# A change to a kernel

A Trainium2 kernel in raw Bass. Each change is traced through the code before it is run; then its result is given, and at the end why.

## The inputs

From the reference program:

~~~python
kernel_name = 'mk_gnn_preln_d2_gnn_r64_387b68'
~~~

The reference program's inputs, by name, type and shape:

~~~text
x: float32 [100000, 64]
src: int32 [25000]
dst: int32 [25000]
edge_attr_64: float32 [25000, 64]
L0_gnn_WQ: float32 [2, 64, 64]
L0_gnn_WK: float32 [2, 64, 64]
L0_gnn_WE: float32 [2, 64, 64]
L0_gnn_WV: float32 [2, 64, 64]
L0_gnn_WO: float32 [2, 64, 64]
L0_gnn_bO: float32 [2, 64]
L0_gnn_ln1_g: float32 [2, 64]
L0_gnn_ln1_b: float32 [2, 64]
L0_gnn_W1: float32 [2, 64, 128]
L0_gnn_b1: float32 [2, 128]
L0_gnn_W2: float32 [2, 128, 64]
L0_gnn_b2: float32 [2, 64]
L0_gnn_ln2_g: float32 [2, 64]
L0_gnn_ln2_b: float32 [2, 64]
L1_gnn_qk_w: float32 [64, 64]
L1_gnn_qk_b: float32 [64]
L1_gnn_v_w: float32 [64, 64]
L1_gnn_v_b: float32 [64]
L1_gnn_o_w: float32 [64, 64]
L1_gnn_o_b: float32 [64]
L1_gnn_ln_g: float32 [64]
L1_gnn_ln_b: float32 [64]
~~~

## The kernel

This version passes the check below. Parts that the changes do not touch are left out, as marked.

~~~python
import concourse.bass as bass
from concourse import mybir
from contextlib import ExitStack
N, D, E = 100000, 64, 25000
HEADS = (4, 4, 1)
GP = 8
ROWS = 128 * GP
UNITS = -(-N // ROWS)
TAIL = (N - (UNITS - 1) * ROWS) // GP
EP, ET = 125, 200
EUNITS = ET // GP
PW = D + 4
EPS, ZEPS = 1e-5, 1e-6
LN_EXP_SET = 6
FAR = 1 << 20
PHASES = [(kind, layer) for layer in range(3) for kind in ("dense", "edge", "fix")]
RAW = [(k, l) for k, l in PHASES if l != 1 and k != "fix"]
def units(phase):
    return UNITS if phase[0] == "dense" else EUNITS
class Count:
    def __init__(self, sem, phases):
        self.sem, self.base, at = sem, {}, 2
        for ph in PHASES:
            self.base[ph] = at
            at += units(ph) if ph in phases else 0
    def done(self, ph, u):
        return self.sem, self.base[ph] + u.n + 1
    def before(self, ph, u, back=2):
        return self.sem, self.base[ph] + u.n + 1 - back
class Slots:
    def __init__(self, sems, phases):
        self.sems, self.base, at = sems, {}, [0, 0]
        for ph in PHASES:
# ... lines 34 to 36 left out
    def done(self, ph, u):
        return self.sems[u.slot], self.base[ph][u.slot] + 16 * (u.turn + 1)
    def before(self, ph, u):
        return self.sems[u.slot], self.base[ph][u.slot] + 16 * u.turn
class Unit:
    def __init__(self, pair, off):
        self.n, self.slot, self.turn = 2 * pair + off, off % 2, pair + off // 2
def periods(eng, count, lo, hi, body):
    def written(u):
        body(lambda k: [Unit(0, u + k)] if 0 <= u + k < count else [])
    first = -(lo // 2) if lo < 0 else 0
    end = max(first, (count - hi) // 2)
    for u in range(-hi, 2 * first):
        written(u)
    if end - first > 1:
        with eng.Fori(first, end) as i:
            for s in range(2):
                body(lambda k, s=s: [Unit(i, s + k)])
    else:
        end = first
    for u in range(2 * end, count - lo):
        written(u)
def build(nc, x, src, dst, edge_attr, WQ, WK, WE, WV, WO, bO, ln1_g, ln1_b, W1, b1, W2, b2, ln2_g, ln2_b,
          qk_w, qk_b, v_w, v_b, o_w, o_b, ln_g, ln_b, out):
    f32, i32 = mybir.dt.float32, mybir.dt.int32
    ALU, ACT, AX = mybir.AluOpType, mybir.ActivationFunctionType, mybir.AxisListType
    ctx = ExitStack()
    with ctx:
        ctx.enter_context(nc.allow_non_contiguous_dma(reason="columns of biases, and single edges"))
        def sb(name, shape, dt=f32):
            return ctx.enter_context(nc.sbuf_tensor(name, shape, dt))
        def pb(name, shape):
            return ctx.enter_context(nc.psum_tensor(name, shape, f32))
        def sem(name):
            return ctx.enter_context(nc.semaphore(name))
        def dram(name, shape):
            return nc.dram_tensor(name, shape, f32)
        normed1 = dram("normed1", [N, D])
# ... lines 75 to 81 stand in the diff
        center = sb("center", [128, 128])
# ... lines 83 to 92 stand in the diff
        w_1 = [sb(f"w_1{l}", [128, 128]) for l in range(2)]
        w_2 = [sb(f"w_2{l}", [128, 64]) for l in range(2)]
        wtmp = sb("wtmp", [64, 3, 128])
        wsum = sb("wsum", [128, 8])
        vec = sb("vec", [128, 32])
        names = {}
        CENTRED = {"bO0": "cb0", "in1": "cb1", "ob": "cb2", "obf": "cbf", "y0": "zb0", "y1": "zb1"}
        def col(name):
            k = names.setdefault(name, len(names))
            return vec[:, k:k + 1]
# ... lines 103 to 107 left out
        dst_f = sb("dst_f", [128, ET])
        shift_f = sb("shift_f", [128, ET])
# ... lines 110 to 115 stand in the diff
        through = sb("through", [128, PW])
        throughT = sb("throughT", [PW, 128])
        carryT = sb("carryT", [PW, 136])
        carry = sb("carry", [128, PW])
        X = sb("X", [128, 2, 2 * GP, D])
        XM = sb("XM", [128, 2, 2 * GP, D])
        SQ0 = sb("SQ0", [128, 2, 2 * GP, D])
        N0 = sb("N0", [128, 2, 2 * GP, D])
        HT = sb("HT", [128, 2, 2, 4, 128])
# ... lines 125 to 129 left out
        ZT = sb("ZT", [128, 2, 4, 128])
# ... lines 131 to 134 left out
        gain_row = sb("gain_row", [128, D])
        shift_row = sb("shift_row", [128, D])
# ... lines 137 to 152 stand in the diff
        st0 = sb("st0", [128, 2, 4, 2 * GP])
        st2 = sb("st2", [128, 2, 4, GP])
        GB = sb("GB", [128, 2, 2 * GP, D])
        IB = sb("IB", [128, 2, 2 * GP], i32)
        banks = pb("banks", [128, 8, 512])
        psT = [banks[:, h, :] for h in range(2)]
        psC = [banks[:, 2 + h, :] for h in range(2)]
# ... lines 160 to 167 stand in the diff
        EDGE = [("edge", l) for l in range(3)]
        FIX = [("fix", l) for l in range(3)]
        UPD = DENSE + FIX
# ... lines 171 to 177 stand in the diff
            return c
        xsum = count("dve", "xsum", RAW)
        xm = count("dve", "xm", RAW)
        sq0 = count("act", "sq0", RAW)
        ss0 = count("dve", "ss0", RAW)
        lg0 = count("act", "lg0", RAW)
        r0 = count("act", "r0", RAW)
        n0 = count("dve", "n0", RAW)
        tp1 = count("pe", "tp1", UPD)
        ht = count("dve", "ht", UPD)
# ... lines 188 to 210 left out
        att = count("dve", "att", FIX)
        tpa = count("pe", "tpa", FIX)
        attT = count("act", "attT", FIX)
        tpe = count("pe", "tpe", EDGE)
# ... lines 215 to 231 stand in the diff
        ld_x = slots("ld_x", RAW)
        ld_n = slots("ld_n", [p for p in PHASES if p not in RAW])
        ld_r = slots("ld_r", BACK)
        ld_ea = slots("ld_ea", EDGE[:2])
        ld_s = slots("ld_s", FIX)
        st_out = slots("st_out", DENSE)
# ... lines 238 to 244 stand in the diff
        phase_end = sem("phase_end")
        w_loaded, w_ready, ones_set, prep = sem("w_loaded"), sem("w_ready"), sem("ones_set"), sem("prep")
# ... lines 247 to 249 left out
        c_turn, c_scan, c_back, c_ready = sem("c_turn"), sem("c_scan"), sem("c_back"), sem("c_ready")
# ... lines 251 to 256 left out
        def barrier(eng, ph):
            eng.drain().then_inc(phase_end, 1)
            eng.wait_ge(phase_end, 5 * (PHASES.index(ph) + 1))
        wide = {ph: (2 if ph[0] == "edge" else 1) * GP for ph in PHASES}
        def w(eng, what):
            eng.wait_ge(*what)
        vectors = []
# ... lines 264 to 270 stand in the diff
            col(f"fb{l}")
            col(f"y{l}")
# ... lines 273 to 279 stand in the diff
            sp.wait_ge(ones_set, 1)
            sp.dma_start(src_i[0:EP, :], src.rearrange("(p t) -> p t", t=ET)).then_inc(e_loaded, 16)
            sp.dma_start(dst_i[0:EP, :], dst.rearrange("(p t) -> p t", t=ET)).then_inc(e_loaded, 16)
            grid = dst.rearrange("(p t) -> p t", t=ET)
            sp.dma_start(prev_i[1:EP, :], grid[0:EP - 1, ET - 1:ET]).then_inc(e_loaded, 16)
            sp.dma_start(next_i[0:EP - 1, :], grid[1:EP, 0:1]).then_inc(e_loaded, 16)
            n_w = 0
            def load(to, what):
                nonlocal n_w
                n_w += 1
                sp.dma_start(to, what).then_inc(w_loaded, 16)
            for name, v in vectors:
                for q in range(2):
                    load(col(name)[64 * q:64 * q + 64, :], v.rearrange("(p a) -> p a", a=1))
            for l in range(2):
# ... lines 295 to 302 stand in the diff
                    load(w_1[l][p, :], W1[l])
                load(w_2[l][:, :], W2[l])
# ... lines 305 to 314 stand in the diff
            def node_rows(t, n, parts=slice(0, 128)):
# ... lines 316 to 319 left out
            def load_x(ph, u):
                p, h = part(ph, u), u.slot
                w(sp, xm.before(ph, u))
                if ph[0] == "dense":
                    sp.dma_start(X[p, h, 0:GP, :], node_rows(table[ph[1]], u.n, p)).then_inc(ld_x.sems[h], 16)
                else:
                    sp.dma_start(X[:, h, :, :], ends[ph[1]][u.n, :, :, :]).then_inc(ld_x.sems[h], 16)
# ... lines 327 to 361 left out
            def update(ph):
                end = -1 if ph in FFN else 0
                def body(at):
                    if ph in RAW:
                        for u in at(5):
                            load_x(ph, u)
                    else:
                        for u in at(4):
                            load_n(ph, u)
                    if ph in FIX:
                        for u in at(5):
                            load_s(ph, u)
                    if ph in DENSE:
                        for u in at(end):
                            store_rows(ph, u)
                    if ph in BACK:
                        for u in at(end + 2):
                            load_r(ph, u)
                return body
# ... lines 381 to 402 stand in the diff
                    if ph in phases:
                        for h in range(2):
                            w(sp, slot.done(ph, Unit((u + 1 - h) // 2 - 1, h)))
                barrier(sp, ph)
            sp.wait_ge(prep, 4)
            for ph in PHASES:
# ... lines 409 to 414 stand in the diff
                               base=0, pattern=[[-1, 128]], channel_multiplier=1).then_inc(pool_set, 1)
            pool.wait_ge(idx_ready, 1)
            pool.drain().then_inc(prep, 1)
            def hold(sem_, value):
                pool.wait_ge(sem_, value)
                pool.sem_inc(passed, 1)
            def gather(l):
                before = l * EUNITS
                def fetch(u, h, k):
                    if l or not (isinstance(k, int) and k == 0):
                        hold(ends_out[h], 16 * (k + l * ((EUNITS + 1 - h) // 2)))
                    pool.tensor_copy(IB[:, h, :], gidx[:, bass.ds(u, 1), :].rearrange("p a k -> p (a k)")).then_inc(idx_copied, 1)
# ... lines 427 to 445 left out
            def scatter(ph):
                def one(i, h):
                    n, u = 2 * i + h, Unit(i, h)
                    hold(sc_out.sems[h], GP * sc_out.base[ph][h] + 16 * GP * i)
                    pool.tensor_copy(IB[:, h, 0:GP], sidx[:, bass.ds(n * GP, GP)]).then_inc(idx_copied, 1)
                    hold(idx_copied, idx_base[0] + n + 1)
                    hold(*last(ph).done(ph, u))
                    for g in range(GP):
                        pool.indirect_dma_start(out=result[ph[1]][:, :],
                                                out_offset=bass.IndirectOffsetOnAxis(ap=IB[:, h, g:g + 1], axis=0),
                                                in_=leaving(ph)[:, h, g, :], in_offset=None,
                                                bounds_check=N - 1, oob_is_err=False).then_inc(sc_out.sems[h], 16)
                with pool.Fori(0, EUNITS // 2) as i:
                    one(i, 0)
                    one(i, 1)
                one(EUNITS // 2, 0)
# ... lines 462 to 471 stand in the diff
        @block.scalar
        def _(act):
            act.add_instruction(mybir.InstLoadActFuncSet(name=nc.get_next_instruction_name(), act_func_set_id=LN_EXP_SET, engine=mybir.EngineType.Activation))
            for c in owner["act"]:
                act.sem_inc(c.sem, 2)
            act.drain().then_inc(prep, 1)
            act.wait_ge(prep, 4)
            def square0(ph, u):
                g = wide[ph]
                w(act, xm.done(ph, u))
                act.activation(SQ0[:, u.slot, 0:g, :], XM[:, u.slot, 0:g, :], ACT.Square).then_inc(sq0.sem, 1)
            def rstd(ph, u, st, g, ss, lg, r):
                h = u.slot
                w(act, ss.done(ph, u))
                act.activation(st[:, h, 2, 0:g], st[:, h, 1, 0:g], ACT.Ln, bias=eps_col, scale=1.0 / D).then_inc(lg.sem, 1)
                w(act, lg.done(ph, u))
                act.activation(st[:, h, 3, 0:g], st[:, h, 2, 0:g], ACT.Exp, scale=-0.5).then_inc(r.sem, 1)
# ... lines 489 to 501 left out
            def turned_out(ph, u):
                h = u.slot
                to = ZT[:, h, :, :].rearrange("p j n -> p (j n)")
# ... lines 505 to 518 left out
            def update(ph):
                end = -1 if ph in FFN else 0
                def body(at):
                    for u in at(end):
                        turned_out(ph, u)
                    for u in at(1):
                        square1(ph, u)
                    if ph in FFN:
                        for u in at(-1):
                            square2(ph, u)
                    if ph in RAW:
                        for u in at(2):
                            rstd(ph, u, st0, GP, ss0, lg0, r0)
                    if ph in FFN:
                        for u in at(0):
                            hidden(ph, u)
                        for u in at(-1):
                            rstd(ph, u, st2, GP, ss2, lg2, r2)
                    for u in at(1):
                        rstd1(ph, u)
                    if ph in FIX:
                        for u in at(2):
                            att_turned(ph, u)
                    if ph in RAW:
                        for u in at(3):
                            square0(ph, u)
                return body
# ... lines 546 to 582 stand in the diff
        @block.vector
        def _(dve):
            for c in owner["dve"]:
                dve.sem_inc(c.sem, 2)
# ... lines 587 to 591 left out
            def chain(ins):
                step(ins)
                dve.wait_ge(ones_set, done[0])
            for t in (dst_i, src_i):
                dve.memset(t[:, :], FAR if t is dst_i else 0)
            dve.memset(prev_i[:, :], -1)
# ... lines 598 to 612 stand in the diff
            dve.memset(center[0:64, 0:64], -1.0 / D)
            dve.memset(center[64:128, 64:128], -1.0 / D)
            dve.wait_ge(pool_set, 2)
            chain(dve.drain())
            dve.tensor_scalar(out=mean[:, :], in0=center[:, :], scalar1=-1.0, scalar2=None, op0=ALU.mult)
            chain(dve.drain())
# ... lines 619 to 623 left out
            chain(dve.drain())
            chain(dve.tensor_tensor(out=cont[:, :], in0=dst_f[:, :], in1=shift_f[:, :], op=ALU.is_equal))
            chain(dve.tensor_tensor_scan(out=head[:, :], data0=cont[:, :], data1=zero_f[:, :], initial=1.0,
# ... lines 627 to 635 stand in the diff
            dve.tensor_copy(sidx[:, :], far_f[:, :])
# ... lines 637 to 639 left out
            dve.drain().then_inc(idx_ready, 1)
            dve.wait_ge(w_loaded, 16 * N_W)
# ... lines 642 to 649 stand in the diff
            for l in range(2):
                dve.tensor_tensor(out=col(f"y{l}"), in0=col(f"s1{l}"), in1=col(f"b2{l}"), op=ALU.add)
# ... lines 652 to 681 left out
            dve.drain().then_inc(prep, 1)
            dve.wait_ge(prep, 4)
            def front_a(ph, u):
                g, h = wide[ph], u.slot
# ... lines 686 to 691 stand in the diff
            def squares0(ph, u):
                g, h = wide[ph], u.slot
                w(dve, sq0.done(ph, u))
                dve.tensor_reduce(out=st0[:, h, 1, 0:g], in_=SQ0[:, h, 0:g, :], axis=AX.X, op=ALU.add).then_inc(ss0.sem, 1)
# ... lines 696 to 710 stand in the diff
                if ph not in FFN:
                    w(dve, zt.before(ph, u))
                dve.scalar_tensor_tensor(out=NT[:, h, :], in0=psC[h], scalar=shift1(ph), in1=R1[:, h, :],
                                         op0=ALU.add, op1=ALU.mult).then_inc(n1.sem, 1)
# ... lines 715 to 719 left out
            def squares2(ph, u):
                w(dve, sq2.done(ph, u))
                dve.tensor_reduce(out=st2[:, u.slot, 1, :], in_=SQ2[:, u.slot, :, :], axis=AX.X, op=ALU.add).then_inc(ss2.sem, 1)
# ... lines 723 to 730 left out
            def residual(ph, u):
                h = u.slot
                w(dve, ld_r.done(ph, u))
                if ph in P1:
# ... lines 735 to 737 left out
                    dve.tensor_tensor(out=XS[:, :, :], in0=X2[:, h, :, :],
                                      in1=shift_row[:, :].unsqueeze(1).to_broadcast([128, GP, D]), op=ALU.add).then_inc(xs.sem, 1)
                    w(dve, xs.done(ph, u))
                    free_out(ph, u)
                    ins = dve.tensor_tensor(out=OUT[:, h, :, :], in0=NG[:, :, :], in1=XS[:, :, :], op=ALU.add)
                else:
                    w(dve, tz.done(ph, u))
                    free_out(ph, u)
                    ins = dve.tensor_tensor(out=OUT[:, h, :, :], in0=rows8(psN), in1=X2[:, h, :, :], op=ALU.add)
                ins.then_inc(res.sem, 1)
            def attention(ph, u):
                h, hh = u.slot, HEADS[ph[1]]
                dve.tensor_copy(CB[:, h, :], head[:, bass.ds(u.n * GP, GP)]).then_inc(fb.sem, 1)
# ... lines 751 to 770 stand in the diff
                        for u in at(2):
                            squares0(ph, u)
# ... lines 773 to 796 left out
                return body
# ... lines 798 to 861 stand in the diff
                dve.wait_ge(c_turn, l + 1)
                dve.tensor_tensor_scan(out=carryT[0:D + hh, 1:129], data0=throughT[0:D + hh, :],
                                       data1=banks[0:D + hh, 0, 0:128], initial=0.0, op0=ALU.mult, op1=ALU.add
                                       ).then_inc(c_scan, 1)
                dve.wait_ge(c_back, l + 1)
                dve.tensor_copy(carry[:, 0:D + hh], banks[:, 1, 0:D + hh]).then_inc(c_ready, 1)
                dve.wait_ge(c_ready, l + 1)
            for ph in PHASES:
# ... lines 870 to 876 stand in the diff
        @block.tensor
        def _(pe):
            for c in owner["pe"]:
                pe.sem_inc(c.sem, 2)
            pe.wait_ge(w_loaded, 16 * N_W)
            pe.wait_ge(pool_set, 2)
            pe.wait_ge(idx_ready, 1)
            for k in range(3):
                pe.transpose(banks[:, k, 0:64], wtmp[:, k, :], ident[0:64, 0:64]).then_inc(w_turned, 1)
# ... lines 886 to 905 left out
            def flat(buf, h):
                return buf[:, h, :, :].rearrange("p j n -> p (j n)")
# ... lines 908 to 944 left out
            def update(ph):
                def body(at):
                    for u in at(1):
                        centred(ph, u)
                    if ph in FFN:
                        for u in at(-1):
                            to_rows(ph, u)
                        for u in at(0):
                            hidden(ph, u)
                    else:
                        for u in at(0):
                            to_rows(ph, u)
                    for u in at(1):
                        variance(ph, u)
                    for u in at(2):
                        tp_in(ph, u)
                        if ph in FIX:
                            tp_att(ph, u)
                    if ph in FFN:
                        for u in at(0):
                            net_out(ph, u)
# ... lines 966 to 972 stand in the diff
                    ins = turn(psX[1], N0, h, GP)
                    if l < 2:
# ... lines 975 to 1016 stand in the diff
_INS = ['x', 'src', 'dst', 'edge_attr_64', 'L0_gnn_WQ', 'L0_gnn_WK', 'L0_gnn_WE', 'L0_gnn_WV', 'L0_gnn_WO', 'L0_gnn_bO',
# ... lines 1018 to 1034 left out
~~~

## The check

Each version is built for the chip and then run in the instruction-level simulator with its race detector on. The run must end, and the outputs must be finite and agree with the reference within bounds. A version can fail by a data race, a semaphore race, a deadlock, NaN or inf, wrong values, a read of memory that it has not written, or a refusal by the build. The simulator fills memory that was never written with NaN and refuses most reads of bytes that still belong to an earlier tile.

## Change 1, to the kernel above

~~~diff
--- before.py
+++ after.py
@@ -75,7 +75,7 @@
         x1 = dram("x1", [N, D])
         ends = [dram(f"ends{l}", [EUNITS, 128, 2 * GP, D]) for l in range(3)]
         targets = [dram(f"targets{l}", [EUNITS, 128, GP, D]) for l in range(3)]
-        sums = [dram(f"sums{l}", [EUNITS, 128, GP, PW]) for l in range(3)]
+        sums = [dram(f"sums{l}", [EUNITS, 128, PW, GP]) for l in range(3)]
         table = [x, normed1, x1]
         result = [normed1, x1, out]
         ident = sb("ident", [128, 128])
@@ -83,10 +83,9 @@
         mean = sb("mean", [128, 128])
         center_in = sb("center_in", [128, 128])
         center_1 = [sb(f"center_1{l}", [128, 128]) for l in range(2)]
-        first_row = sb("first_row", [128, 128])
-        bias_kv = sb("bias_kv", [128, 4, 128])
-        bias_q = sb("bias_q", [128, 8, 64])
-        w_kv = [sb(f"w_kv{l}", [128, 128]) for l in range(3)]
+        heads = [sb(f"heads{k}", [128, 2 * n]) for k, n in enumerate((4, 1))]
+        w_k = [sb(f"w_k{l}", [128, 128]) for l in range(2)]
+        w_v = [sb(f"w_v{l}", [128, 128]) for l in range(3)]
         w_q = [sb(f"w_q{l}", [128, 128]) for l in range(3)]
         w_e = [sb(f"w_e{l}", [128, 128]) for l in range(2)]
         w_o = [sb(f"w_o{l}", [128, 128]) for l in range(3)]
@@ -110,6 +109,7 @@
         far_f = sb("far_f", [128, ET])
         zero_f = sb("zero_f", [128, ET])
         cont = sb("cont", [128, ET])
+        inner = sb("inner", [128, ET])
         head = sb("head", [128, ET])
         gidx = sb("gidx", [128, EUNITS, 2 * GP], i32)
         sidx = sb("sidx", [128, ET], i32)
@@ -137,16 +137,17 @@
         OUT = sb("OUT", [128, 2, GP, D])
         X2 = sb("X2", [128, 2, GP, D])
         EA = sb("EA", [128, 2, GP, D])
-        EAT = sb("EAT", [128, 4, 128])
-        QS = sb("QS", [128, GP, D])
-        PR = sb("PR", [128, GP, D])
-        PR2 = sb("PR2", [128, GP, D])
-        SC = sb("SC", [128, 2, GP * 4])
-        PAY = sb("PAY", [128, 2, GP, PW])
-        S = sb("S", [128, 2, GP, PW])
-        SIN = sb("SIN", [128, 2, GP, PW])
-        T = sb("T", [128, 2, GP, PW])
-        ZR = sb("ZR", [128, 2, 2, GP * 4])
+        EAT = sb("EAT", [128, 2, 4, 128])
+        QS = sb("QS", [128, 512])
+        PR = sb("PR", [128, 512])
+        PR2 = sb("PR2", [128, 512])
+        SC = sb("SC", [128, GP * 4])
+        PAY = sb("PAY", [128, 2, PW, GP])
+        FL = sb("FL", [128, 2, PW, GP])
+        S = sb("S", [128, 2, PW, GP])
+        SIN = sb("SIN", [128, 2, PW, GP])
+        T = sb("T", [128, 2, PW, GP])
+        ZR = sb("ZR", [128, 2, 2, 4, GP])
         ATT = sb("ATT", [128, 2, GP, D])
         ATTT = sb("ATTT", [128, 2, 4, 128])
         CB = sb("CB", [128, 2, GP])
@@ -160,8 +161,8 @@
         psH = [banks[:, 4 + q, :] for q in range(2)]
         psZ, psN = banks[:, 6, :], banks[:, 7, :]
         psX = [banks[:, k, :] for k in range(3)]
-        psKV = banks[:, 3:5, :].rearrange("p q (j c) -> p j q c", c=128)
-        psQ, psE = banks[:, 5, :], banks[:, 6, :]
+        psQ, psK, psE, psV = (banks[:, k, :] for k in range(3, 7))
+        psS = banks[:, 7, 0:GP * 4]
         def rows8(ap):
             return ap.rearrange("p (g d) -> p g d", d=D)
         DENSE = [("dense", l) for l in range(3)]
@@ -171,7 +172,7 @@
         FFN = [p for p in UPD if p[1] < 2]
         BACK = [p for p in UPD if p[1] > 0]
         P1 = [p for p in UPD if p[1] == 1]
-        owner = {"dve": [], "act": [], "pe": []}
+        owner = {"dve": [], "act": [], "pe": [], "pool": []}
         def count(eng, name, phases):
             c = Count(sem(name), phases)
             owner[eng].append(c)
@@ -215,17 +216,19 @@
         hs = count("act", "hs", EDGE)
         hd = count("act", "hd", EDGE)
         ea = count("act", "ea", EDGE[:2])
-        pq = count("pe", "pq", EDGE)
-        pkv = count("pe", "pkv", EDGE)
+        mq = count("pe", "mq", EDGE)
+        mk = count("pe", "mk", EDGE)
+        me = count("pe", "me", EDGE[:2])
+        mv = count("pe", "mv", EDGE)
         qs = count("act", "qs", EDGE)
         pr = count("dve", "pr", EDGE)
         pr2 = count("dve", "pr2", EDGE[:2])
-        sc = count("dve", "sc", EDGE)
+        sc = count("pe", "sc", EDGE)
         cl = count("dve", "cl", EDGE)
-        cl2 = count("dve", "cl2", EDGE)
         ex = count("act", "ex", EDGE)
+        fl = count("pool", "fl", EDGE)
         pv = count("dve", "pv", EDGE)
-        cb = count("dve", "cb", EDGE)
+        on = count("dve", "on", EDGE)
         sw = count("dve", "sw", EDGE)
         def slots(name, phases):
             return Slots([sem(f"{name}{h}") for h in range(2)], phases)
@@ -238,7 +241,6 @@
         st_n = slots("st_n", [EDGE[0], EDGE[2]])
         st_s = slots("st_s", EDGE)
         sc_out = slots("sc_out", FIX)
-        sweep = sem("sweep")
         gathered = [sem(f"gathered{h}") for h in range(2)]
         ends_out = [sem(f"ends_out{h}") for h in range(2)]
         idx_copied = sem("idx_copied")
@@ -264,7 +266,7 @@
         for l in range(2):
             vectors += [(f"bO{l}", bO[l]), (f"g1{l}", ln1_g[l]), (f"s1{l}", ln1_b[l]), (f"b2{l}", b2[l]),
                         (f"g2{l}", ln2_g[l]), (f"s2{l}", ln2_b[l])]
-        vectors += [("ob", o_b), ("vb", v_b), ("lg", ln_g), ("ls", ln_b)]
+        vectors += [("qkb", qk_b), ("ob", o_b), ("vb", v_b), ("lg", ln_g), ("ls", ln_b)]
         for name, _ in vectors:
             col(name)
         for l in range(2):
@@ -273,7 +275,7 @@
             col(f"zb{l}")
         for name in ("in1", "obf", "cb0", "cb1", "cb2", "cbf"):
             col(name)
-        N_W = 2 * len(vectors) + 2 + 2 * (2 * 4 + 2 + 2 + 1) + 2 * 3 + 4 + 8 + 2
+        N_W = 2 * len(vectors) + 2 + 2 * (2 * 6 + 1) + 2 * 3 + 2
         block = ctx.enter_context(nc.Block())
         @block.sync
         def _(sp):
@@ -295,8 +297,8 @@
                 load(col(f"fb{l}"), b1[l].rearrange("(p a) -> p a", a=1))
                 for q in range(2):
                     p = slice(64 * q, 64 * q + 64)
-                    load(w_kv[l][p, 0:64], WK[l])
-                    load(w_kv[l][p, 64:128], WV[l])
+                    load(w_k[l][p, p], WK[l])
+                    load(w_v[l][p, p], WV[l])
                     load(w_q[l][p, p], WQ[l])
                     load(w_e[l][p, p], WE[l])
                     load(w_o[l][p, p], WO[l])
@@ -305,10 +307,6 @@
             for k, m in enumerate((qk_w, v_w, o_w)):
                 for q in range(2):
                     load(wtmp[:, k, 64 * q:64 * q + 64], m)
-            for j in range(4):
-                load(bias_kv[0:1, j, 0:64], qk_b.rearrange("(a n) -> a n", a=1))
-            for g in range(8):
-                load(bias_q[0:1, g, :], qk_b.rearrange("(a n) -> a n", a=1))
             load(gain_row[:, :], ln2_g[1:2, :].to_broadcast([128, D]))
             load(shift_row[:, :], ln2_b[1:2, :].to_broadcast([128, D]))
             assert n_w == N_W, (n_w, N_W)
@@ -381,22 +379,22 @@
             def edges(ph):
                 def body(at):
                     if ph in RAW:
-                        for u in at(3):
+                        for u in at(4):
                             load_x(ph, u)
                         for u in at(1):
                             store_targets(ph, u)
-                    for u in at(2):
+                    for u in at(3):
                         if ph not in RAW:
                             load_n(ph, u)
                         if ph[1] < 2:
                             load_ea(ph, u)
-                    for u in at(0):
+                    for u in at(-1):
                         store_sums(ph, u)
                 return body
             def run(ph):
                 u = units(ph)
                 if ph[0] == "edge":
-                    periods(sp, u, 0, 3, edges(ph))
+                    periods(sp, u, -1, 4, edges(ph))
                 else:
                     periods(sp, u, -1, 6, update(ph))
                 for slot, phases in ((st_out, DENSE), (st_n, [EDGE[0], EDGE[2]]), (st_s, EDGE)):
@@ -409,6 +407,8 @@
                 run(ph)
         @block.gpsimd
         def _(pool):
+            for c in owner["pool"]:
+                pool.sem_inc(c.sem, 2)
             pool.memset(ident[:, :], 0.0).then_inc(pool_set, 1)
             pool.wait_ge(pool_set, 1)
             pool.affine_select(out=ident[:, :], in_=ident[:, :], compare_op=ALU.not_equal, fill=1.0,
@@ -462,10 +462,33 @@
                 idx_base[0] += EUNITS
                 for h in range(2):
                     pool.wait_ge(sc_out.sems[h], GP * (sc_out.base[ph][h] + 16 * ((EUNITS + 1 - h) // 2)))
+            def flags(ph, u):
+                hold(*sw.before(ph, u))
+                pool.tensor_copy(CB[:, u.slot, :], cont[:, bass.ds(u.n * GP, GP)])
+                pool.tensor_copy(FL[:, u.slot, :, :], inner[:, bass.ds(u.n * GP, GP)].unsqueeze(1).to_broadcast([128, PW, GP])
+                                 ).then_inc(fl.sem, 1)
+            def norm_x(ph, u):
+                g, h = 2 * GP, u.slot
+                hold(*r0.done(ph, u))
+                hold(*tpe.before(ph, u))
+                hold(*st_n.before(ph, u))
+                pool.tensor_tensor(out=N0[:, h, :, :], in0=XM[:, h, :, :],
+                                   in1=st0[:, h, 3, :].unsqueeze(2).to_broadcast([128, g, D]), op=ALU.mult
+                                   ).then_inc(n0.sem, 1)
+            def edges(ph):
+                def body(at):
+                    if ph in RAW:
+                        for u in at(1):
+                            norm_x(ph, u)
+                    for u in at(0):
+                        flags(ph, u)
+                return body
             pool.wait_ge(prep, 4)
             for ph in PHASES:
                 if ph[0] == "dense":
                     gather(ph[1])
+                if ph[0] == "edge":
+                    periods(pool, EUNITS, 0, 1, edges(ph))
                 if ph[0] == "fix":
                     scatter(ph)
                 barrier(pool, ph)
@@ -546,37 +569,43 @@
             def edges(ph):
                 l = ph[1]
                 hh = HEADS[l]
-                def one(u):
+                def queries(u):
+                    w(act, mq.done(ph, u))
+                    if l < 2:
+                        act.activation(QS[:, :], psQ, ACT.Copy).then_inc(qs.sem, 1)
+                    else:
+                        act.activation(QS[:, :], psQ, ACT.Identity, bias=col("qkb"), scale=1.0).then_inc(qs.sem, 1)
+                def weights(u):
+                    w(act, cl.done(ph, u))
+                    act.activation(PAY[:, u.slot, D:D + hh, :].rearrange("p k g -> p g k"),
+                                   SC[:, 0:GP * hh].rearrange("p (g k) -> p g k", k=hh), ACT.Exp).then_inc(ex.sem, 1)
+                def ends_turned(u):
                     w(act, tpe.done(ph, u))
-                    for k, s_ in ((0, hs), (1, hd)):
-                        w(act, (pkv if k == 0 else pq).before(ph, u, 1))
-                        to = HT[:, 0, k, :, :].rearrange("p j n -> p (j n)")
+                    for k, s_ in ((1, hd), (0, hs)):
+                        to = HT[:, u.slot, k, :, :].rearrange("p j n -> p (j n)")
                         if l == 1:
                             act.activation(to, psX[k], ACT.Identity, bias=col("s20"), scale=col("g20")).then_inc(s_.sem, 1)
                         else:
-                            act.activation(to, psX[k], ACT.Copy).then_inc(s_.sem, 1)
+                            act.activation(to, psX[k], ACT.Relu).then_inc(s_.sem, 1)
                     if l < 2:
-                        act.activation(EAT[:, :, :].rearrange("p j n -> p (j n)"), psX[2], ACT.Copy).then_inc(ea.sem, 1)
-                    w(act, pq.done(ph, u))
-                    w(act, pr.before(ph, u, 1))
-                    act.activation(QS[:, :, :], rows8(psQ), ACT.Copy).then_inc(qs.sem, 1)
-                    w(act, cl2.done(ph, u))
-                    w(act, sw.before(ph, u))
-                    act.activation(PAY[:, u.slot, :, D:D + hh], SC[:, 1, 0:GP * hh].rearrange("p (g k) -> p g k", k=hh),
-                                   ACT.Exp).then_inc(ex.sem, 1)
+                        act.activation(EAT[:, u.slot, :, :].rearrange("p j n -> p (j n)"), psX[2], ACT.Copy).then_inc(ea.sem, 1)
                 def body(at):
                     if ph in RAW:
                         for u in at(1):
+                            rstd(ph, u, st0, 2 * GP, ss0, lg0, r0)
+                    for u in at(-1):
+                        weights(u)
+                    for u in at(0):
+                        queries(u)
+                    if ph in RAW:
+                        for u in at(2):
                             square0(ph, u)
-                    for u in at(0):
-                        one(u)
-                    if ph in RAW:
-                        for u in at(1):
-                            rstd(ph, u, st0, 2 * GP, ss0, lg0, r0)
+                    for u in at(1):
+                        ends_turned(u)
                 return body
             for ph in PHASES:
                 if ph[0] == "edge":
-                    periods(act, units(ph), 0, 1, edges(ph))
+                    periods(act, units(ph), -1, 2, edges(ph))
                 else:
                     periods(act, units(ph), -1, 3, update(ph))
                 barrier(act, ph)
@@ -598,15 +627,12 @@
             dve.memset(next_i[:, :], -1)
             for t in (EA, S, X, N0, X2):
                 dve.memset(t[:, :, :, :], 0.0)
-            for t in (first_row, vec, *w_q, *w_e, *w_o):
+            for t in (vec, *heads, *w_k, *w_v, *w_q, *w_e, *w_o):
                 dve.memset(t[:, :], 0.0)
-            dve.memset(bias_kv[:, :, :], 0.0)
-            dve.memset(bias_q[:, :, :], 0.0)
             dve.memset(zero_f[:, :], 0.0)
             dve.memset(carryT[:, :], 0.0)
             dve.memset(PAY[:, :, :, :], 0.0)
             chain(dve.drain())
-            dve.memset(first_row[0:1, :], 1.0)
             dve.memset(eps_col, EPS)
             dve.memset(center[:, :], 0.0)
             chain(dve.drain())
@@ -627,9 +653,20 @@
                                          op0=ALU.mult, op1=ALU.add))
             dve.tensor_copy(through[:, :], head[:, ET - 1:ET].to_broadcast([128, PW]))
             dve.memset(cont[:, 0:1], 0.0)
+            chain(dve.drain())
+            chain(dve.tensor_copy(inner[:, :], cont[:, :]))
             dve.tensor_copy(shift_f[:, 0:ET - 1], dst_f[:, 1:ET])
             dve.tensor_copy(shift_f[:, ET - 1:ET], next_i[:, :])
             chain(dve.drain())
+            dve.memset(inner[:, :].rearrange("p (u g) -> p u g", g=GP)[:, :, 0:1], 0.0)
+            for k, n in enumerate((4, 1)):
+                for q in range(2):
+                    for m in range(n):
+                        dve.tensor_reduce(out=heads[k][:, q * n + m:q * n + m + 1],
+                                          in_=ident[:, 64 * q + 64 // n * m:64 * q + 64 // n * (m + 1)], axis=AX.X, op=ALU.add)
+            chain(dve.drain())
+            for k, n in enumerate((4, 1)):
+                dve.tensor_scalar(out=heads[k][:, :], in0=heads[k][:, :], scalar1=float(D // n) ** -0.5, scalar2=None, op0=ALU.mult)
             chain(dve.tensor_tensor(out=far_f[:, :], in0=dst_f[:, :], in1=shift_f[:, :], op=ALU.is_equal))
             chain(dve.scalar_tensor_tensor(out=far_f[:, :], in0=far_f[:, :], scalar=float(FAR), in1=dst_f[:, :],
                                            op0=ALU.mult, op1=ALU.add))
@@ -642,8 +679,7 @@
             dve.wait_ge(w_turned, 3)
             for q in range(2):
                 p = slice(64 * q, 64 * q + 64)
-                dve.tensor_copy(w_kv[2][p, 0:64], banks[p, 0, 0:64])
-                dve.tensor_copy(w_kv[2][p, 64:128], banks[p, 1, 0:64])
+                dve.tensor_copy(w_v[2][p, p], banks[p, 1, 0:64])
                 dve.tensor_copy(w_q[2][p, p], banks[p, 0, 0:64])
                 dve.tensor_copy(w_o[2][p, p], banks[p, 2, 0:64])
             dve.drain().then_inc(w_taken, 1)
@@ -686,6 +722,8 @@
                 w(dve, ld_x.done(ph, u))
                 dve.tensor_reduce(out=st0[:, h, 0, 0:g], in_=X[:, h, 0:g, :], axis=AX.X, op=ALU.add).then_inc(xsum.sem, 1)
                 w(dve, xsum.done(ph, u))
+                if ph[0] == "edge":
+                    w(dve, n0.before(ph, u))
                 dve.scalar_tensor_tensor(out=XM[:, h, 0:g, :], in0=st0[:, h, 0, 0:g].unsqueeze(2).to_broadcast([128, g, D]),
                                          scalar=-1.0 / D, in1=X[:, h, 0:g, :], op0=ALU.mult, op1=ALU.add
                                          ).then_inc(xm.sem, 1)
@@ -696,15 +734,18 @@
             def norm_x(ph, u):
                 g, h = wide[ph], u.slot
                 w(dve, r0.done(ph, u))
-                w(dve, (tpe if ph[0] == "edge" else tp1).before(ph, u))
-                if ph[0] == "edge":
-                    w(dve, st_n.before(ph, u))
+                w(dve, tp1.before(ph, u))
                 dve.scalar_tensor_tensor(out=N0[:, h, 0:g, :], in0=XM[:, h, 0:g, :], scalar=0.0,
                                          in1=st0[:, h, 3, 0:g].unsqueeze(2).to_broadcast([128, g, D]),
                                          op0=ALU.max, op1=ALU.mult).then_inc(n0.sem, 1)
             def h_turned(ph, u):
                 w(dve, tp1.done(ph, u))
-                dve.tensor_copy(HT[:, u.slot, 0, :, :].rearrange("p j n -> p (j n)"), psT[u.slot]).then_inc(ht.sem, 1)
+                to = HT[:, u.slot, 0, :, :].rearrange("p j n -> p (j n)")
+                if ph in FIX and ph[1] != 1:
+                    ins = dve.tensor_scalar(out=to, in0=psT[u.slot], scalar1=0.0, scalar2=None, op0=ALU.max)
+                else:
+                    ins = dve.tensor_copy(to, psT[u.slot])
+                ins.then_inc(ht.sem, 1)
             def norm1(ph, u):
                 h = u.slot
                 w(dve, r1.done(ph, u))
@@ -751,20 +792,21 @@
                 w(dve, fb.done(ph, u))
                 w(dve, ld_s.done(ph, u))
                 for g in range(GP):
-                    ins = dve.scalar_tensor_tensor(out=T[:, h, g, 0:D + hh], in0=carry[:, 0:D + hh], scalar=CB[:, h, g:g + 1],
-                                                   in1=SIN[:, h, g, 0:D + hh], op0=ALU.mult, op1=ALU.add)
+                    ins = dve.scalar_tensor_tensor(out=T[:, h, 0:D + hh, g], in0=carry[:, 0:D + hh], scalar=CB[:, h, g:g + 1],
+                                                   in1=SIN[:, h, 0:D + hh, g], op0=ALU.mult, op1=ALU.add)
                 ins.then_inc(ts.sem, 1)
                 w(dve, ts.done(ph, u))
-                z = [ZR[:, h, k, 0:GP * hh].rearrange("p (g k) -> p g k", k=hh) for k in range(2)]
-                dve.tensor_scalar(out=z[0], in0=T[:, h, :, D:D + hh], scalar1=ZEPS if ph[1] < 2 else 0.0, scalar2=None,
+                z = [ZR[:, h, k, 0:hh, :] for k in range(2)]
+                dve.tensor_scalar(out=z[0], in0=T[:, h, D:D + hh, :], scalar1=ZEPS if ph[1] < 2 else 0.0, scalar2=None,
                                   op0=ALU.add).then_inc(ze.sem, 1)
                 w(dve, ze.done(ph, u))
                 dve.reciprocal(out=z[1], in_=z[0]).then_inc(zr.sem, 1)
                 w(dve, zr.done(ph, u))
                 w(dve, tpa.before(ph, u))
                 dve.tensor_tensor(out=ATT[:, h, :, :].rearrange("p g (k d) -> p g k d", k=hh),
-                                  in0=T[:, h, :, 0:D].rearrange("p g (k d) -> p g k d", k=hh),
-                                  in1=z[1].unsqueeze(3).to_broadcast([128, GP, hh, D // hh]), op=ALU.mult).then_inc(att.sem, 1)
+                                  in0=T[:, h, 0:D, :].rearrange("p (k d) g -> p g k d", k=hh),
+                                  in1=z[1].rearrange("p k g -> p g k").unsqueeze(3).to_broadcast([128, GP, hh, D // hh]),
+                                  op=ALU.mult).then_inc(att.sem, 1)
             def update(ph):
                 def body(at):
                     if ph in RAW:
@@ -798,64 +840,58 @@
             def edges(ph):
                 l = ph[1]
                 hh = HEADS[l]
-                def score(u):
-                    w(dve, pkv.done(ph, u))
+                def products(u):
                     w(dve, qs.done(ph, u))
-                    dve.tensor_tensor(out=PR[:, :, :].rearrange("p (j q) d -> p j q d", q=2), in0=psKV[:, :, :, 0:64],
-                                      in1=QS[:, :, :].rearrange("p (j q) d -> p j q d", q=2), op=ALU.mult).then_inc(pr.sem, 1)
+                    w(dve, mk.done(ph, u))
+                    if l == 2:
+                        dve.scalar_tensor_tensor(out=PR[:, :], in0=psK, scalar=col("qkb"), in1=QS[:, :], op0=ALU.add,
+                                                 op1=ALU.mult).then_inc(pr.sem, 1)
+                        return
+                    dve.tensor_tensor(out=PR[:, :], in0=psK, in1=QS[:, :], op=ALU.mult).then_inc(pr.sem, 1)
                     w(dve, pr.done(ph, u))
-                    prod = PR
-                    if l < 2:
-                        prod = PR2
-                        dve.tensor_tensor(out=PR2[:, :, :], in0=rows8(psE), in1=PR[:, :, :], op=ALU.mult).then_inc(pr2.sem, 1)
-                        w(dve, pr2.done(ph, u))
-                    dve.tensor_reduce(out=SC[:, 0, 0:GP * hh], in_=prod[:, :, :].rearrange("p g (k d) -> p (g k) d", k=hh),
-                                      axis=AX.X, op=ALU.add).then_inc(sc.sem, 1)
+                    w(dve, me.done(ph, u))
+                    dve.tensor_tensor(out=PR2[:, :], in0=psE, in1=PR[:, :], op=ALU.mult).then_inc(pr2.sem, 1)
+                def clip(u):
                     w(dve, sc.done(ph, u))
-                    scale = (D // hh) ** -0.5
-                    dve.tensor_scalar(out=SC[:, 0, 0:GP * hh], in0=SC[:, 0, 0:GP * hh], scalar1=scale, scalar2=5.0,
-                                      op0=ALU.mult, op1=ALU.min).then_inc(cl.sem, 1)
-                    w(dve, cl.done(ph, u))
-                    w(dve, ex.before(ph, u, 1))
-                    dve.tensor_scalar(out=SC[:, 1, 0:GP * hh], in0=SC[:, 0, 0:GP * hh], scalar1=-5.0, scalar2=None,
-                                      op0=ALU.max).then_inc(cl2.sem, 1)
+                    dve.tensor_scalar(out=SC[:, 0:GP * hh], in0=psS[:, 0:GP * hh], scalar1=5.0, scalar2=-5.0,
+                                      op0=ALU.min, op1=ALU.max).then_inc(cl.sem, 1)
                 def message(u):
                     h = u.slot
-                    dve.tensor_copy(CB[:, h, :], cont[:, bass.ds(u.n * GP, GP)]).then_inc(cb.sem, 1)
                     w(dve, ex.done(ph, u))
-                    for q in range(2):
-                        pay = PAY[:, h, :, :].rearrange("p (j q) c -> p q j c", q=2)[:, q, :, :]
-                        ins = dve.tensor_tensor(out=pay[:, :, 0:D].rearrange("p j (k d) -> p j k d", k=hh),
-                                                in0=psKV[:, :, q, 64:128].rearrange("p j (k d) -> p j k d", k=hh),
-                                                in1=pay[:, :, D:D + hh].unsqueeze(3).to_broadcast([128, 4, hh, D // hh]),
-                                                op=ALU.mult)
-                    ins.then_inc(pv.sem, 1)
+                    w(dve, mv.done(ph, u))
+                    dve.tensor_tensor(out=PAY[:, h, 0:D, :].rearrange("p (k d) g -> p g k d", k=hh),
+                                      in0=psV.rearrange("p (g k d) -> p g k d", k=hh, d=D // hh),
+                                      in1=PAY[:, h, D:D + hh, :].rearrange("p k g -> p g k").unsqueeze(3)
+                                      .to_broadcast([128, GP, hh, D // hh]), op=ALU.mult).then_inc(pv.sem, 1)
+                def go_on(u):
+                    h = u.slot
                     w(dve, pv.done(ph, u))
-                    w(dve, cb.done(ph, u))
+                    w(dve, fl.done(ph, u))
+                    dve.scalar_tensor_tensor(out=PAY[:, h, 0:D + hh, 0], in0=S[:, 1 - h, 0:D + hh, GP - 1], scalar=CB[:, h, 0:1],
+                                             in1=PAY[:, h, 0:D + hh, 0], op0=ALU.mult, op1=ALU.add).then_inc(on.sem, 1)
+                def sums_of(u):
+                    h = u.slot
+                    w(dve, on.done(ph, u))
                     w(dve, st_s.before(ph, u))
-                    for g in range(GP):
-                        prev = S[:, h, g - 1, 0:D + hh] if g else S[:, 1 - h, GP - 1, 0:D + hh]
-                        ins = dve.scalar_tensor_tensor(out=S[:, h, g, 0:D + hh], in0=prev, scalar=CB[:, h, g:g + 1],
-                                                       in1=PAY[:, h, g, 0:D + hh], op0=ALU.mult, op1=ALU.add)
-                        if g < GP - 1:
-                            ins.then_inc(sweep, 1)
-                            dve.wait_ge(sweep, (GP - 1) * (l * EUNITS + u.n) + g + 1)
-                    ins.then_inc(sw.sem, 1)
-                    w(dve, sw.done(ph, u))
+                    flat_ = [b[:, h, 0:D + hh, :].rearrange("p c g -> p (c g)") for b in (S, FL, PAY)]
+                    dve.tensor_tensor_scan(out=flat_[0], data0=flat_[1], data1=flat_[2], initial=0.0,
+                                           op0=ALU.mult, op1=ALU.add).then_inc(sw.sem, 1)
                 def body(at):
                     if ph in RAW:
                         for u in at(1):
+                            squares0(ph, u)
+                    for u in at(-1):
+                        clip(u)
+                    if ph in RAW:
+                        for u in at(2):
                             front_a(ph, u)
+                    for u in at(-1):
+                        message(u)
                     for u in at(0):
-                        score(u)
-                    if ph in RAW:
-                        for u in at(1):
-                            squares0(ph, u)
-                    for u in at(0):
-                        message(u)
-                    if ph in RAW:
-                        for u in at(1):
-                            norm_x(ph, u)
+                        products(u)
+                    for u in at(-1):
+                        go_on(u)
+                        sums_of(u)
                 return body
             def carry_over(l):
                 hh = HEADS[l]
@@ -870,7 +906,7 @@
                 if ph[0] == "fix":
                     carry_over(ph[1])
                 if ph[0] == "edge":
-                    periods(dve, units(ph), 0, 1, edges(ph))
+                    periods(dve, units(ph), -1, 2, edges(ph))
                 else:
                     periods(dve, units(ph), -1, 3, update(ph))
                 barrier(dve, ph)
@@ -966,7 +1002,9 @@
                 return body
             def edges(ph):
                 l = ph[1]
-                def one(u):
+                hh = HEADS[l]
+                sel = heads[1 if l == 2 else 0]
+                def turn_ends(u):
                     h = u.slot
                     w(pe, (n0 if ph in RAW else ld_n).done(ph, u))
                     turn(psX[0], N0, h)
@@ -975,42 +1013,45 @@
                         w(pe, ld_ea.done(ph, u))
                         ins = turn(psX[2], EA, h)
                     ins.then_inc(tpe.sem, 1)
+                def keys(u):
                     w(pe, hd.done(ph, u))
-                    if l == 2:
-                        pe.matmul(psQ, first_row[:, :], bias_q[:, :, :].rearrange("p g d -> p (g d)"), start=True, stop=True)
-                    for j in range(4):
-                        ins = pe.matmul(psQ[:, 128 * j:128 * j + 128], HT[:, 0, 1, j, :], w_q[l][:, :],
-                                        start=l < 2, stop=True, skip_group_check=l == 2)
+                    pe.matmul(psQ, w_q[l][:, :], flat(HT[:, :, 1, :, :], u.slot), start=True, stop=True).then_inc(mq.sem, 1)
+                    w(pe, hs.done(ph, u))
+                    pe.matmul(psK, (w_k[l] if l < 2 else w_q[2])[:, :], flat(HT[:, :, 0, :, :], u.slot), start=True, stop=True
+                              ).then_inc(mk.sem, 1)
                     if l < 2:
                         w(pe, ea.done(ph, u))
-                        w(pe, pr2.before(ph, u, 1))
-                        for j in range(4):
-                            ins = pe.matmul(psE[:, 128 * j:128 * j + 128], EAT[:, j, :], w_e[l][:, :], start=True, stop=True)
-                    ins.then_inc(pq.sem, 1)
+                        pe.matmul(psE, w_e[l][:, :], flat(EAT, u.slot), start=True, stop=True).then_inc(me.sem, 1)
+                def values(u):
                     w(pe, pv.before(ph, u, 1))
-                    if l == 2:
-                        for q in range(2):
-                            pe.matmul(banks[:, 3 + q, :], first_row[:, :], bias_kv[:, :, :].rearrange("p j c -> p (j c)"),
-                                      start=True, stop=True)
                     for j in range(4):
-                        for q in range(2):
-                            p = slice(64 * q, 64 * q + 64)
-                            ins = pe.matmul(banks[:, 3 + q, 128 * j:128 * j + 128], HT[p, 0, 0, j, :], w_kv[l][p, :],
-                                            start=l < 2, stop=True, skip_group_check=l == 2)
-                    ins.then_inc(pkv.sem, 1)
+                        ins = pe.matmul(psV[:, 128 * j:128 * j + 128], HT[:, u.slot, 0, j, :], w_v[l][:, :], start=True, stop=True)
+                    ins.then_inc(mv.sem, 1)
+                def scores(u):
+                    w(pe, (pr2 if l < 2 else pr).done(ph, u))
+                    w(pe, cl.before(ph, u, 1))
+                    for j in range(4):
+                        ins = pe.matmul(psS[:, 2 * hh * j:2 * hh * (j + 1)], (PR2 if l < 2 else PR)[:, 128 * j:128 * j + 128],
+                                        sel[:, :], start=True, stop=True)
+                    ins.then_inc(sc.sem, 1)
                 def body(at):
                     for u in at(0):
-                        one(u)
+                        keys(u)
+                        values(u)
+                    for u in at(1):
+                        turn_ends(u)
+                    for u in at(0):
+                        scores(u)
                 return body
             for ph in PHASES:
                 if ph[0] == "fix":
                     hh = HEADS[ph[1]]
-                    pe.transpose(banks[0:D + hh, 0, 0:128], S[:, (EUNITS - 1) % 2, GP - 1, 0:D + hh], ident[:, :]).then_inc(c_turn, 1)
+                    pe.transpose(banks[0:D + hh, 0, 0:128], S[:, (EUNITS - 1) % 2, 0:D + hh, GP - 1], ident[:, :]).then_inc(c_turn, 1)
                     pe.wait_ge(c_scan, ph[1] + 1)
                     pe.transpose(banks[:, 1, 0:D + hh], carryT[0:D + hh, 0:128], ident[0:D + hh, 0:D + hh]).then_inc(c_back, 1)
                     pe.wait_ge(c_ready, ph[1] + 1)
                 if ph[0] == "edge":
-                    periods(pe, units(ph), 0, 0, edges(ph))
+                    periods(pe, units(ph), 0, 1, edges(ph))
                 else:
                     periods(pe, units(ph), -1, 2, update(ph))
                 barrier(pe, ph)
~~~

### Trace

1. Hunks in order.
- DRAM `sums` becomes `[EUNITS,128,PW,GP]`.
- `first_row`, `bias_kv`, `bias_q`, `w_kv` go; `heads`, `w_k`, `w_v`, `inner` come.
- `EAT` gets two slots; `QS`, `PR`, `PR2` become `[128,512]`; `SC` is single. `PAY`, `S`, `SIN`, `T` are channel-major; `FL` is new; `ZR` is reshaped.
- Edge banks: psX 0-2, psQ 3, psK 4, psE 5, psV 6, psS 7.
- Counters `mq`, `mk`, `me`, `mv`, `fl`, `on` replace `pq`, `pkv`, `cl2`, `cb`, `sweep`; `sc` moves to PE. `n0` is incremented by Pool in edge phases.
- `qkb` column, N_W and weight loads change.
- SP edges run with lo -1, hi 4; Pool gains `flags` and `norm_x`; ACT is split into `weights`, `queries`, `ends_turned`.
- DVE setup builds `inner` and `heads`; `XM` gets a wait; relu moves; `attention` follows the layout; DVE and PE edges are restaged.

2. N_W. Per layer the loads are `fb` 1, then per q: w_k, w_v, w_q, w_e, w_o, w_1 = 6, so 12, then w_2 1: 14, and 28 for two layers. The formula has 2 + 2*13 = 28. wtmp gives 6 and the rows 2. The assert holds. Named columns: 12+5 vectors, fb/y/zb 6, six more: 29 of 32. The place of `eps_col` is left out.

3. SBUF growth: FL 4352, EAT 2048, inner 800, weights 1024, heads 40, less 4608 and 128: about 3.5 KiB. The total cannot be formed.

4. Setup. `cont[:,0:1]` is zeroed, drained, copied to `inner` under `chain`, and after another drain `inner` is zeroed at each g=0. `heads` are memset, summed from `ident` after `pool_set` 2, drained, then scaled. For n=4, q=1, m=3 the slice is 112:128. Scale 16**-0.5 before the clip equals the old scaling. PE first uses `heads` in an edge phase, after barriers. The memsets of w_k and w_v precede the first chained drain, which SP awaits by `ones_set` before loading.

5. Arithmetic. psQ is `w_q.T @ HT`: partitions (q,d), columns (j,n). `w_q`, `w_k`, `w_e` are block diagonal, so a per-partition `qkb` is the right bias; layer 2 uses w_q[2] for keys and adds `qkb` in both factors. `scores` multiplies PR2[:,128j..] transposed by sel, giving columns 2*hh*j+q*hh+m, that is (g k) with g=2j+q. psV columns are 128j+64q+d, that is 64g+d. Four `start=True` matmuls share a bank: the Trainium skill's PSUM page says the flag clears bits, not data, and nothing accumulates here. Closed.

6. Does the flat scan leak between channels? FL is 0 at g=0, so S[c,0]=PAY[c,0], into which `go_on` has added cont times S[1-h,c,7]. At u=0, CB[:,0,0]=0, and S slot 1 is zero at layer 0 and finite old data later. At g=1..7 the recurrence is the old one. The PE carry transpose reads S slot 0 (unit 24), GP-1: correct.

7. Relu. Pool writes XM*rstd unclipped. ACT evacuates with Relu for l 0 and 2; layer 1 keeps the affine form. Stored targets are unclipped, and `h_turned` applies max for FIX with l != 1. Rstd is positive, so relu commutes. Dense `norm_x` keeps max. Whether a left-out line reads the stored targets as rows for a residual is not visible. Relu sits in every activation set according to the Trainium skill's ScalarE page.

8. `periods`. DVE (-1,2), count 25: first=1, end=11; prologue -2..1, loop 2..21, tail 22..25. At -2, front_a(0); at 25, the -1 stages take unit 24. SP: -4..1, 2..19, 20..25. Pool and PE (0,1): -1, 0..23, 24. ACT matches DVE. Off -1 gives slot 1, turn i-1. Every unit is met once.

9. PSUM reuse.
- psX: turn_ends(n+1) follows keys(n), which waits hd, hs and ea of n.
- psQ: keys(u) waits hd(u), made by ends_turned(u), behind queries(u-1) on ACT, which is strict FIFO per the Trainium skill.
- psK, psE: scores(u-1) waited pr2(u-1) (pr for layer 2) before keys(u) on PE.
- psV: `pv.before(ph, u, 1)`. psS: `cl.before(ph, u, 1)`.
No bank has two engines at once.

10. SBUF reuse.
- QS: queries(u) waits mq(u), after scores(u-1), which waited for the products.
- PR, PR2: products(u) waits mk(u), behind scores(u-1); PE matmuls complete in order.
- SC: clip(u) follows message(u-1), which waited ex(u-1).
- HT, EAT slots: ends_turned(u) waits tpe(u), issued after values(u-1) and so after every reader of u-2.
- PAY: the old `sw.before` wait on ACT is gone. weights(u) waits cl(u); clip(u) at period u+1 is behind sums_of(u-2) at period u-1 on DVE. Ordered.

11. Does go_on(u) read S before sums_of(u-1) has landed? The same-engine case needs a semaphore. `w(dve, pv.done(ph, u))` waits on message(u), a DVE instruction after sums_of(u-1); the FIFO completes the scan first. `sums_of` waits `on.done`, so the in-place PAY write is seen. `st_s.before` guards S against the store from two units back.

12. Pool. flags(u) holds sw(u-2), covering readers of FL and CB. The CB copy has no increment, but `fl` rides on the following FL copy. The Trainium skill says a core starts N+1 after its share of N, and completion needs all eight cores, so fl implies CB. No Pool instruction here reads what another core wrote. norm_x(u) holds r0(u), tpe(u-2) and st_n. XM is rewritten by front_a(u+2) only after n0(u), which also implies sq0(u). `fl` gets its 2 from the new owner loop before prep. `n0` changes hands only across barriers. Both inputs are SBUF, legal for Pool.

13. Deadlock at period n=10. DVE: squares0(11) needs ACT square0(11), period 9. ACT rstd(11) needs it next, so Pool norm_x(11) runs; PE turn_ends(11) and SP store_targets(11) follow. clip(9) needs scores(9), PE period 9. front_a(12) needs n0(10), Pool period 9, and load_x(12), SP period 8. weights(9) follows clip(9); message(9) needs it and mv(9). PE values(10) needs pv(9), no later work. products(10) needs queries(10), which needs keys(10), which needs hd(10) from ACT period 9. go_on(9) needs fl(9), which needs sw(7). SP load_x(14) needs xm(12). No cycle. At u=0 each `before` is base-1 or lower, already met.

14. Layout consumers. `attention` indexes T, SIN and ZR as [c,g]; ZR `[hh, GP]` matches T[:,h,D:D+hh,:]. Message's in1 has free steps (1,8,0), three free dims; the old in1 (136,1,0) had three too. psK, psE and psV each appear once per instruction, so one PSUM input. Unused channels 65..67 in layer 2 hold finite old data. The slices of store_sums and load_s are left out; S, SIN and `sums` share one shape.

15. No printed line gives a fault. The riskiest access is go_on's read of S[1-h], closed by `w(dve, pv.done(ph, u))`; next is the PAY write by ACT, closed by `w(act, cl.done(ph, u))`. What remains is in left-out lines: sums slices, residual source, space. The forecast is that the version ends, race-free, with right values.

Verdict before the run: it passes the check (chance of passing: 82 in 100).

### Result

The version passed the check.

## Why change 1 passed

A near version failed with a data race:

~~~text
RaceCondition: Single-core race (core 0)
READ(cont) without proper synchronization with prior op WRITE(cont) which is DVE instruction #41, but this READ is only synchronized with DVE instructions through #39.
Prior Instruction I-3813 : DVE Memset out=[dt.float32@cont_set:[[200, 128], [1, 1]]] mode=Const constant=0 
Current Instruction I-3814 : DVE TensorCopy out=[dt.float32@inner_set:[[200, 128], [1, 200]]] in=[dt.float32@cont_set:[[200, 128], [1, 200]]] 
~~~

From that version to this one:

~~~diff
--- before.py
+++ after.py
@@ -654,5 +654,6 @@
             dve.tensor_copy(through[:, :], head[:, ET - 1:ET].to_broadcast([128, PW]))
             dve.memset(cont[:, 0:1], 0.0)
-            dve.tensor_copy(inner[:, :], cont[:, :])
+            chain(dve.drain())
+            chain(dve.tensor_copy(inner[:, :], cont[:, :]))
             dve.tensor_copy(shift_f[:, 0:ET - 1], dst_f[:, 1:ET])
             dve.tensor_copy(shift_f[:, ET - 1:ET], next_i[:, :])
~~~

The easiest place to break is the DVE setup, where the new `inner` is copied from `cont` right after `dve.memset(cont[:, 0:1], 0.0)`.

Here `chain(dve.drain())` stands between them. `chain` makes DVE wait on `ones_set` for the drain, so the copy starts after the memset has finished. The copy is itself under `chain`, and another drain precedes the memset that zeroes `inner` at g = 0.

The near version lacked that drain and wait. Its message names exactly this pair: the Memset of `cont`, DVE instruction #41, and I-3814, the TensorCopy into `inner`, synchronized only through #39. The deciding rule comes from the message and from the Trainium skill's VectorE page: program order on VectorE alone does not make a read after a write safe.

By the code, a stale first column would not survive, since `inner` column 0 is zeroed later. The near fault is thus an ordering fault whose effect on values is likely nil (not run on a chip).

In the edge loop the same rule is kept for `S` by `w(dve, pv.done(ph, u))` in `go_on`, and for `PAY` by `w(dve, on.done(ph, u))` in `sums_of`.

The trace in hindsight. The forecast was right. Step 4 holds the deciding line, "drained, copied to `inner` under `chain`", but only describes it and does not ask what happens without the drain. Step 15 ranked the read of `S` and the write of `PAY` first; both are closed correctly in steps 11 and 10.

Step 13 is false in "At u=0 each `before` is base-1 or lower". With back 1, as in `pv.before(ph, u, 1)` and `cl.before(ph, u, 1)`, the value is base + 0 + 1 - 1 = base, and `Slots.before` also gives base. Both are met already, so its conclusion stands.

Steps 2, 7, 14 and 15 left doubts on omitted lines: `eps_col`, the residual source, the `sums` slices and space. The pass settles these for the checker.

To carry over. When a change to DVE setup code adds a copy that reads a tile written by the DVE instruction just before it, look for an explicit drain or a semaphore wait that covers that instruction between the two, even where a later write covers the affected column.
